# A change to a kernel

A Trainium2 kernel in raw Bass. Each change is traced through the code before it is run; then its result is given, and at the end why.

## The inputs

From the reference program:

~~~python
kernel_name = 'mk_gnn_resnorm_d4_gnn_r64_3a9c32'
~~~

The reference program's inputs, by name, type and shape:

~~~text
x: float32 [100000, 32]
src: int32 [25000]
dst: int32 [25000]
edge_type_86: int32 [25000]
edge_weight: float32 [25000]
L1_gnn_w: float32 [4, 32, 32]
L1_gnn_fc_w: float32 [1, 64]
L1_gnn_fc_b: float32 [1]
L1_gnn_bias: float32 [32]
L2_gnn_weight: float32 [16, 32, 32]
L2_gnn_w_comp: float32 [86, 16]
L2_gnn_self_loop_weight: float32 [32, 32]
L2_gnn_A1_w: float32 [32, 32]
L2_gnn_A1_b: float32 [32]
L2_gnn_A2_w: float32 [32, 32]
L2_gnn_A2_b: float32 [32]
L2_gnn_rel_emb: float32 [86, 32]
~~~

## The kernel

This version passes the check below. Parts that the changes do not touch are left out, as marked.

~~~python
from contextlib import ExitStack, contextmanager
import concourse.bass as bass
from concourse import mybir
ALU = mybir.AluOpType
ACT = mybir.ActivationFunctionType
AX = mybir.AxisListType
F32 = mybir.dt.float32
F16 = mybir.dt.float16
BF16 = mybir.dt.bfloat16
I32 = mybir.dt.int32
P = 128
BIG = 1.0e30
EPS = 1e-5
class Steps:
    def __init__(self, eng, sem, trips=None):
        self.eng, self.sem, self.n, self.off, self.trips, self.dyn = eng, sem, 0, None, trips, 0
    def plus(self, a, b):
        return b if a is None else a + b
    def do(self, ins):
        ins.then_inc(self.sem, 1)
        self.n += 1
    def wait(self, behind=0):
        v = self.off
        if self.dyn:
            v = self.plus(v, self.trips * self.dyn)
        self.eng.wait_ge(self.sem, self.plus(v, self.n - behind))
    def seq(self, ins):
        self.do(ins)
        self.wait()
# ... lines 30 to 47 left out
def gnn_resnorm(nc, x, src, dst, etype, eweight, w1, fc_w, fc_b, bias1, w2, w_comp, w_self, A1w, A1b, A2w, A2b,
                rel_emb, out):
    N, D = x.shape
    E = src.shape[0]
    T = -(-E // P)
    EP = P * T
# ... lines 54 to 57 left out
    NB_COL = 256
    NA_CH = -(-(N + 1) // (NB_COL * P))
    HB_COL = 784
    HH = HB_COL // 2
    HA_CH = -(-(N + 1) // (HB_COL * P))
    NT_ROWS = HA_CH * P * HB_COL
    CU = 4
# ... lines 65 to 78 stand in the diff
    OOB = 2 * N
    NODE_P = 125
    NROWS = N // NODE_P
    CH = 20
    CR = NROWS // CH
    GT = 4
    NG = T // GT
    assert K_STEPS - 4 == ROUNDS - 1 and T % (2 * U) == 0 and T % GT == 0 and D == 32 and NROWS % CH == 0 and NG % 2 == 1
    ctx = ExitStack()
    with ctx:
# ... lines 89 to 95 stand in the diff
        list_d = [nc.dram_tensor("sums_by_list0", (ZROW + 1, TW), F32).ap(),
                  nc.dram_tensor("sums_by_list1", (ZROW + 1, D), F32).ap()]
        pay_d = nc.dram_tensor("payload", (ZROW + 1, 4), F32).ap()
# ... lines 99 to 106 stand in the diff
        RB = sb("RB", [P, T * RW])
# ... lines 108 to 117 stand in the diff
        e_f = lambda name: sb(name, [P, T], F32)
        srci, dsti, etyi = e_i("srci"), e_i("dsti"), e_i("etyi")
# ... lines 120 to 126 stand in the diff
        xsi, xdi = e_i("xsi"), e_i("xdi")
        act0 = e_f("act0")
        osi, odi = xsi, etyi
        c1, c2, c3, ginf = e_f("c1"), e_f("c2"), e_f("c3"), b_s
        t1w = sb("t1w", [P, CW])[:, :]
        vq = wide_f("posf")
        posf = vq[:, 0:T]
        qi, ti = sb("qi", [P, LW], I32), sb("ti", [P, LW], I32)
        dmask, dfirst, dend = e_f("dmask"), e_f("dfirst"), e_f("dend")
        t1c, t2c, t3 = wide_f("t1"), wide_f("t2"), e_f("t3")
        t1, t2 = t1c[:, 0:T], t2c[:, 0:T]
        iota_h = sb("iota_h", [P, NA_CH * P], F16)
        ident = sb("ident", [P, P])
# ... lines 140 to 211 left out
        bdy, bdm = sb("bdy", [P, GT * D]), sb("bdm", [P, GT * D])
# ... lines 213 to 224 left out
        xt = sb("xt", [P, 2, P])
# ... lines 226 to 228 left out
        xg = sb("xg", [P, 2, P])
# ... lines 230 to 232 left out
        car = sb("car", [P, D])
        tl = sb("tl", [P, D])
        RC = 2 * U
# ... lines 236 to 239 left out
        nxs = (sb("nx", [P, CR * D])[:, :], YW[:, at + GT * P:at + GT * P + CR * D])
        assert at + GT * P + CR * D <= CW * D
# ... lines 242 to 247 stand in the diff
        s_in = sem("edges_loaded")
        s_w = sem("weights_loaded")
        s_bd = sem("basis_weights_loaded")
        s_zr = sem("zero_row_set")
        s_ztab = sem("zero_rows_written")
        s_const = sem("pool_constants_ready")
# ... lines 254 to 259 left out
        s_tick = [sem(f"tick_{e}") for e in ("pool", "act", "dve", "pe", "sp")]
# ... lines 261 to 280 left out
        s_tail = sem("tails_ready")
        s_carry = sem("carries_ready")
        s_tab = sem("table_tile_ready")
        s_tabw = sem("table_written")
# ... lines 285 to 295 left out
        s_x1, s_x1w = sem("x1_ready"), [sem(f"x1_{side}_written") for side in ("dst", "src")]
        s_srt = [sem(f"sorted_{side}_staged") for side in ("dst", "src")]
        s_sget = [[sem(f"sorted_{side}_landed{h}") for h in range(2)] for side in ("dst", "src")]
        s_gw = sem("single_attention_written")
        s_sort, s_dup = sem("sorted_steps"), sem("repeated_attention_ready")
# ... lines 301 to 307 stand in the diff
        s_wb = sem("blocks_built")
        s_ei = sem("exponentials_wanted")
# ... lines 310 to 318 left out
        s_fst, s_fget = sem("list_rows_staged"), [sem(f"list_rows_landed{h}") for h in range(2)]
# ... lines 320 to 340 left out
        s_rmm = sem("relation_rows_ready")
        s_rcp = sem("relation_rows_copied")
# ... lines 343 to 349 stand in the diff
        dense = lambda a, w: a[0:EP, :].rearrange("(p t) d -> p (t d)", t=T)
        PASS_OUT_DST = 0
# ... lines 352 to 359 left out
        def list_dma(pool, v, n, a, b, w, table, scatter=False):
            with pool.Fori(0, n) as i:
                for h in range(2):
                    pool.wait_ge(s_lslot[v], i * 2 + (list_slot_count(a, b, n) + h))
                    pool.sem_inc(s_tick[0], 1)
                    for j in range(CU):
                        off = bass.IndirectOffsetOnAxis(ap=cidx[:, h, j:j + 1], axis=0)
                        row = cring[:, h, j * w:(j + 1) * w]
# ... lines 368 to 410 left out
        def _(sp):
# ... lines 412 to 416 left out
            sp.dma_start(relf[0:NR, NB:RW], rel_emb).then_inc(s_w, 16)
# ... lines 418 to 428 left out
            sp.dma_start(b_fcb[:, :], fc_b.partition_broadcast(P)).then_inc(s_w, 16)
            for j in range(4):
# ... lines 431 to 444 stand in the diff
                flat = tab[0:ZROW, :].rearrange("(p j) w -> p (j w)", p=P)
                width = CW * tab.shape[1]
                for at_ in range(0, width, width // 2):
                    sp.dma_start(flat[:, at_:at_ + width // 2], RB[:, 0:width // 2]).then_inc(s_expzw, 16)
# ... lines 449 to 455 left out
            def node_store(c, b=0):
                sp.wait_ge(s_nok, c + 1)
                sp.sem_inc(s_tick[4], 1)
                sp.dma_start(node_rows(out, c), nxs[b][0:NODE_P, :]).then_inc(s_nout, 16)
            def node_stored(c):
                sp.wait_ge(s_nout, c * 16 + 16)
                sp.sem_inc(s_tick[4], 1)
# ... lines 463 to 469 left out
            with sp.Fori(0, CH // 2 - 1) as m:
                for b in range(2):
# ... lines 472 to 481 stand in the diff
            def write_list(v, n, tile, w, k=0):
                sp.wait_ge(s_ltab[v], k + 1)
                sp.sem_inc(s_tick[4], 1)
# ... lines 485 to 489 left out
            n0 = sp.value_load(trips_i[0][0:1, 0:1], min_val=1, max_val=CW // (2 * CU))
# ... lines 491 to 495 left out
            write_list(1, n1, SW, D)
            with sp.Fori(0, K_STEPS - 4) as k:
# ... lines 498 to 504 stand in the diff
                sp.wait_ge(s_pput[h], nd * (16 * CU))
                sp.sem_inc(s_tick[4], 1)
# ... lines 507 to 514 stand in the diff
            for h in range(2):
                sp.wait_ge(s_tput[h], ns * (16 * CU))
# ... lines 517 to 528 stand in the diff
            pool.memset(ones[:, :], 1.0).then_inc(s_const, 1)
            pool.memset(up[:, :], 1.0).then_inc(s_const, 1)
            pool.memset(low[:, :], 1.0).then_inc(s_const, 1)
            pool.iota(iota_h[:, :], pattern=[[1, NA_CH * P]], base=0, channel_multiplier=0,
                      allow_small_or_imprecise_dtypes=True).then_inc(s_const, 1)
            pool.wait_ge(s_const, 5)
            pool.affine_select(out=ident[:, :], in_=ident[:, :], compare_op=ALU.not_equal, fill=1.0, base=0,
                               pattern=[[-1, P]], channel_multiplier=1).then_inc(s_const, 1)
            pool.affine_select(out=up[:, :], in_=up[:, :], compare_op=ALU.is_gt, fill=0.0, base=0,
                               pattern=[[1, P]], channel_multiplier=-1).then_inc(s_const, 1)
            pool.affine_select(out=low[:, :], in_=low[:, :], compare_op=ALU.is_gt, fill=0.0, base=0,
                               pattern=[[-1, P]], channel_multiplier=1).then_inc(s_const, 1)
            pool.iota(iota_w, pattern=[[1, HB_COL]], base=0, channel_multiplier=0,
                      allow_small_or_imprecise_dtypes=True).then_inc(s_const, 1)
            pool.iota(ramp_c[:, :], pattern=[[-1, LW]], base=CW, channel_multiplier=0,
                      allow_small_or_imprecise_dtypes=True).then_inc(s_const, 1)
            pool.iota(pb[:, 0:1], pattern=[[1, 1]], base=0, channel_multiplier=CW,
                      allow_small_or_imprecise_dtypes=True).then_inc(s_const, 1)
            pool.iota(pneg[:, :], pattern=[[1, 1]], base=0, channel_multiplier=-1,
                      allow_small_or_imprecise_dtypes=True).then_inc(s_const, 1)
            pool.iota(pb[:, 1:2], pattern=[[1, 1]], base=CW, channel_multiplier=T,
                      allow_small_or_imprecise_dtypes=True).then_inc(s_const, 1)
            pool.wait_ge(s_ids, 1)
            gather_edges(pool, x[:, :], xsi, XS, D, s_xs)
# ... lines 553 to 559 stand in the diff
            pool.wait_ge(s_fullw, 16)
            list_dma(pool, 0, n0, 0, 0, TW, full_d[:, :])
# ... lines 562 to 565 left out
            pool.wait_ge(s_ltabw[0], n0 * 16)
            pool.sem_inc(s_tick[0], 1)
            def fetch_rows(n, idx, table, dest, staged_s, landed_s, k=0):
                width = 2 * CU * D
                get0, step0 = (n * (16 * CU), n * 4) if k else (0, 0)
                def take(h, at_, landed):
                    pool.wait_ge(landed_s[h], landed)
                    pool.sem_inc(s_tick[0], 1)
                    pool.tensor_copy(out=dest[:, bass.ds(at_, CU * D)], in_=ring[:, h, 0:CU * D]).then_inc(staged_s, 1)
                def issue(h, i, staged):
                    pool.tensor_copy(out=aidx[:, h, 0:CU], in_=idx[:, bass.ds(i * (2 * CU) + h * CU, CU)]
                                     ).then_inc(staged_s, 1)
                    pool.wait_ge(staged_s, staged)
                    pool.sem_inc(s_tick[0], 1)
                    for j in range(CU):
                        pool.indirect_dma_start(out=ring_row(h, j, D), out_offset=None, in_=table,
                                                in_offset=bass.IndirectOffsetOnAxis(ap=aidx[:, h, j:j + 1], axis=0)
                                                ).then_inc(landed_s[h], 16)
                plus = lambda a, b: a + b if k else b
                for h in range(2):
                    issue(h, 0, plus(step0, h + 1))
                with pool.Fori(1, n) as i:
                    for h in range(2):
                        take(h, i * width + (h * CU * D - width), plus(get0, i * (16 * CU)))
                        issue(h, i, plus(step0, i * 4 + 2 * h))
                for h in range(2):
                    take(h, n * width + (h * CU * D - width), n * (16 * CU * (k + 1)))
# ... lines 593 to 609 left out
            def put_rest(trip, first, n, put_s):
                with pool.Fori(first, n) as i:
                    trip(i)
                for h in range(2):
                    pool.wait_ge(put_s[h], n * (16 * CU))
                    pool.sem_inc(s_tick[0], 1)
# ... lines 616 to 625 left out
            for k in range(K_STEPS - 3):
                pool.wait_ge(s_ltabw[1], n1 * (16 * (k + 1)))
                pool.sem_inc(s_tick[0], 1)
                list_dma(pool, 1, n1, k + 2, k + 2, D, list_d[1][:, :])
                if k + 1 < STEP_PUTS:
# ... lines 631 to 649 stand in the diff
                        pool.wait_ge(s_aput[h], i * (16 * CU))
                        pool.sem_inc(s_tick[0], 1)
# ... lines 652 to 654 left out
                    pool.sem_inc(s_tick[0], 1)
# ... lines 656 to 659 left out
                for h in range(2):
                    pool.wait_ge(s_aget[h], i * (16 * CU) + 16 * CU)
                    pool.sem_inc(s_tick[0], 1)
                    for j in range(CU):
                        pool.indirect_dma_start(out=attd_d[:, :], out_offset=bass.IndirectOffsetOnAxis(
                            ap=aidx[:, h, CU + j:CU + j + 1], axis=0), in_=ring_row(h, j, D), in_offset=None,
                            bounds_check=EP - 1, oob_is_err=False).then_inc(s_aput[h], 16)
# ... lines 667 to 670 left out
            for h in range(2):
                pool.wait_ge(s_aput[h], m0 * (16 * CU))
                pool.sem_inc(s_tick[0], 1)
# ... lines 674 to 676 left out
            for h in range(2):
                pool.wait_ge(s_aput[h], n0 * (16 * CU))
                pool.sem_inc(s_tick[0], 1)
            put_rows(ns, qi, SA, D, att_d[:, :], s_dset, s_dput, EP - 1)
            def out_src_slot(n, b):
                pool.wait_ge(s_oslot, n + 1)
                pool.sem_inc(s_tick[0], 1)
# ... lines 684 to 687 left out
            pool.wait_ge(s_nout, 16 * CH)
# ... lines 689 to 695 stand in the diff
            pool.indirect_dma_start(out=out[:, :], out_offset=bass.IndirectOffsetOnAxis(ap=cidx[:, 0, 0:1], axis=0),
# ... lines 697 to 699 left out
            for b in range(2):
                pool.wait_ge(s_oland[b], 16 * U * ROUNDS)
            for h in range(2):
                pool.wait_ge(s_land[h], land_count(PASS_OUT_DST, ROUNDS - 1))
        def bc3(ap, n):
            return ap.unsqueeze(2).to_broadcast([ap.shape[0], ap.shape[1], n])
# ... lines 706 to 708 left out
        def _(dve):
# ... lines 710 to 969 left out
            def expand(t3_, bits=range(7, -1, -1)):
# ... lines 971 to 978 stand in the diff
            dve.wait_ge(s_nout, 16 * CH)
# ... lines 980 to 1002 left out
            nd, ns = (dve.value_load(trips_i[v][0:1, 0:1], min_val=1, max_val=CW // (2 * CU)) for v in (2, 3))
# ... lines 1004 to 1029 left out
            pos, row = lkey[:, 0:CW], lval[:, 0:CW]
# ... lines 1031 to 1037 left out
                                          op1=ALU.mult))
            st.do(V.tensor_scalar(drow[:, 0:T], row[:, 0:T], float(OOB), None, ALU.add))
# ... lines 1040 to 1045 stand in the diff
            expand(posf[:, :].unsqueeze(2))
            st.seq(V.scalar_tensor_tensor(out=posf[:, :], in0=posf[:, :], scalar=-1.0, in1=t1[:, :], op0=ALU.add,
# ... lines 1048 to 1067 left out
            def carries():
                dve.sem_inc(s_tail, 1)
# ... lines 1070 to 1077 stand in the diff
                if enter:
# ... lines 1079 to 1092 stand in the diff
                st.do(V.tensor_scalar(t2[:, :], t2[:, :], t1[:, T - 1:T], None, ALU.mult))
                st.wait()
# ... lines 1095 to 1103 stand in the diff
                st.do(V.tensor_scalar(ends[:, 0:T - 1], mask[:, 1:T], -1.0, 1.0, ALU.mult, ALU.add))
                st.do(V.tensor_reduce(tm[:, :], fcar[:, :], AX.X, ALU.max))
# ... lines 1106 to 1118 left out
            def chunk(t, i, w=D):
                return t[:, bass.ds(i * (RC * w), RC * w)].rearrange("p (t d) -> p t d", d=w)
            cols2 = lambda t, i: t[:, bass.ds(i * RC, RC)]
            def norm_chunk(tiles, i, sq_area=None):
# ... lines 1123 to 1143 left out
                for m, t in enumerate(tiles):
                    st.do(V.tensor_tensor(chunk(t, i), chunk(t, i), bc3(part(roots, m), D), ALU.mult))
                st.wait()
# ... lines 1147 to 1153 stand in the diff
                    st.seq(V.tensor_reduce(mean, chunk(t, i), AX.X, ALU.add))
                    st.seq(V.scalar_tensor_tensor(out=chunk(t, i), in0=bc3(mean, D), scalar=-1.0 / D, in1=chunk(t, i),
                                                  op0=ALU.mult, op1=ALU.add))
                    dve.sem_inc(s_sqw, 1)
                def variance(i):
                    dve.wait_ge(s_sqr, sq0 + i + 1)
                    st.seq(V.tensor_reduce(halves_[i % 2], areas[i % 2].rearrange("p (t d) -> p t d", d=D), AX.X, ALU.add))
                    dve.sem_inc(s_rtw, 1)
                def scale(i):
                    dve.wait_ge(s_rtr, rt0 + i + 1)
                    st.seq(V.reciprocal(inv, halves_[i % 2]))
                    st.do(V.tensor_tensor(chunk(t, i), chunk(t, i), bc3(inv, D), ALU.mult))
                    if both:
                        st.seq(V.reciprocal(all_roots[i % 2], all_roots[i % 2]))
                        st.do(V.tensor_tensor(cols2(rr, i), all_roots[i % 2], halves_[i % 2], ALU.mult))
                    st.wait()
                    last_ops(i)
                for i in range(ROUNDS + 2):
                    if i < ROUNDS:
                        center(i)
                    if i >= 2:
                        scale(i - 2)
                    if 1 <= i <= ROUNDS:
                        variance(i - 1)
# ... lines 1178 to 1184 stand in the diff
                st.do(V.memset(lkey, 0.0))
                st.do(V.memset(lval, 0.0))
# ... lines 1187 to 1460 left out
            for i in range(3, ROUNDS):
                first_parts(i)
# ... lines 1463 to 1485 stand in the diff
                out=chunk(XD, i), in0=chunk(XD, i), scalar=1 + ALPHA, in1=chunk(S, i), op0=ALU.mult, op1=ALU.add)), none)
            dve.sem_inc(s_x1, 1)
            i4 = e4w[:, :].rearrange("p (j w) -> p j w", w=4)
# ... lines 1489 to 1495 left out
            st.do(V.tensor_scalar(qi[:, 0:CW], t1c[:, :], float(ZROW), None, ALU.add))
            st.do(V.memset(ti[:, CW:LW], OOB))
# ... lines 1498 to 1508 stand in the diff
                dve.sem_inc(tick, 1)
# ... lines 1510 to 1573 left out
            def add_first(scale):
                with sg.trip_loop(2) as i:
                    e = sq_p[:, 0:2 * CU * D].rearrange("p (t d) -> p t d", d=D)
                    rows = SA[:, bass.ds(i * (2 * CU * D), 2 * CU * D)].rearrange("p (t d) -> p t d", d=D)
# ... lines 1578 to 1580 left out
                    sg.seq(V.tensor_tensor(rows, rows, e, ALU.add))
                    dve.sem_inc(tick, 1)
# ... lines 1583 to 1588 stand in the diff
                st.seq(V.tensor_scalar(hi, chunk(XS, i), 0.0, None, ALU.add))
                st.seq(V.tensor_tensor(lo, chunk(XS, i), hi, ALU.subtract))
# ... lines 1591 to 1654 left out
            dve.wait_ge(s_rcp, NG + 1)
            with st.loop(ROUNDS, 1 + 13 * RG) as i:
                relation_groups(i)
            dve.wait_ge(s_self, NG + 2)
# ... lines 1659 to 1664 left out
            st.seq(V.tensor_tensor(S[:, :], S[:, :], Y[:, :], ALU.add))
            st.seq(V.tensor_scalar(S[:, :], S[:, :], 0.0, None, ALU.max))
# ... lines 1667 to 1673 stand in the diff
                norm_chunk((XD,), i, sq_area=sq_s)
            held, row, rowsq, heldx = c3, y4[:, 0, :], y4[:, 1, :], cidx[:, 0, 0:1]
# ... lines 1676 to 1678 left out
            st.seq(V.tensor_reduce(tm[:, :], t2[:, :], AX.X, ALU.add))
# ... lines 1680 to 1686 stand in the diff
                    return V.tensor_scalar(ridx[:, h, :], cols(idx, i, h), 0.0, None, ALU.add)
                return fill
            def out_dst(i):
# ... lines 1690 to 1696 left out
                if not isinstance(i, int):
                    last = S[:, bass.ds(i * (RC * D) - D, D)]
# ... lines 1699 to 1724 left out
        def _(act):
            A = nc.scalar
# ... lines 1727 to 1764 left out
            def norm_acts(t, areas, between=None, both=False):
                sq0, rt0 = nsquare[0], nroot[0]
                for i in range(ROUNDS + 1):
                    if i < ROUNDS:
                        act.wait_ge(s_sqw, sq0 + i + 1)
                        A.activation(areas[i % 2], t[:, i * RC * D:(i + 1) * RC * D], ACT.Square).then_inc(s_sqr, 1)
                    if i:
                        half = roots[:, ((i - 1) % 2) * RC:((i - 1) % 2 + 1) * RC]
                        act.wait_ge(s_rtw, rt0 + i)
                        if both:
                            A.activation(all_roots[(i - 1) % 2], half, ACT.Sqrt, scale=ROOTS["all"][0] / D,
                                         bias=eps_t["all"][:, 0:1])
                        A.activation(half, half, ACT.Sqrt, scale=ROOTS["norm"][0] / D,
                                     bias=eps_t["norm"][:, 0:1]).then_inc(s_rtr, 1)
                        if between:
                            between(i - 1)
                nsquare[0] += ROUNDS
                nroot[0] += ROUNDS
            def copy_transposed(i, b):
                act.wait_ge(s_ohT, i + 1)
                act.sem_inc(tick, 1)
                for k in range(2):
                    last = A.activation(ohaT[b][:, 2 * k:2 * k + 2, :].rearrange("p j n -> p (j n)"),
# ... lines 1788 to 1792 left out
            with act.Fori(0, nd) as k:
                for b in range(2):
# ... lines 1795 to 1797 left out
                    for m in range(2):
                        last = A.activation(rhi[1 - b][:, 2 * m:2 * m + 2, :].rearrange("p c n -> p (c n)"),
                                            bank[m][:, :], ACT.Copy)
                    last.then_inc(s_rhi, 1)
# ... lines 1802 to 1804 left out
            A.activation(t2[:, :], t2[:, :], ACT.Sqrt).then_inc(s_sro, 1)
# ... lines 1806 to 1808 left out
            n0 = act.value_load(trips_i[0][0:1, 0:1], min_val=1, max_val=CW // (2 * CU))
            act.wait_ge(s_ltabw[0], n0 * 16)
            act.sem_inc(tick, 1)
            A.activation(RB[:, 0:T * D], YW[:, 0:T * D], ACT.Copy).then_inc(s_val0, 1)
# ... lines 1813 to 1843 stand in the diff
                act.sem_inc(tick, 1)
# ... lines 1845 to 1848 left out
                A.activation(xg[:, j % 2, :].rearrange("p (t d) -> p t d", d=D), edges_g(t3_, g),
                             ACT.Copy).then_inc(s_stg[k], 1)
            act.wait_ge(s_ei, 1)
            A.activation(z4w[:, :], z4w[:, :], ACT.Exp).then_inc(s_eo, 1)
            act.wait_ge(s_trips[3], 1)
            ns = act.value_load(trips_i[3][0:1, 0:1], min_val=1, max_val=CW // (2 * CU))
# ... lines 1855 to 1916 left out
        def _(pe):
# ... lines 1918 to 1962 left out
            def rank_counts(i, b):
# ... lines 1964 to 1973 left out
                for j in range(4):
                    g = bank[5 + j // 2][:, (j % 2) * NB_COL:(j % 2 + 1) * NB_COL]
                    for c in range(NA_CH):
                        for m, part in enumerate((rhi, rlo)):
                            last = M.matmul(g, ohaT[b][:, j, c * P:(c + 1) * P], part[b][:, c, :],
# ... lines 1979 to 2011 left out
            with pe.Fori(0, K_STEPS - 4) as k:
                pe.wait_ge(s_tail, k + (n_carry + 1))
                pe.sem_inc(tick, 1)
                M.matmul(bank[7][:, 0:D], dcar[:, :], tl[:, :], start=True, stop=True).then_inc(s_carry, 1)
            n_carry += K_STEPS - 4
            carry(dcar, D)
# ... lines 2018 to 2039 stand in the diff
                last = M.transpose(bank[4][:, h * P:(h + 1) * P], tl[:, h:h + 1].to_broadcast([P, P]), ident[:, :])
            last.then_inc(s_tr, 1)
# ... lines 2042 to 2045 left out
            ns = pe.value_load(trips_i[3][0:1, 0:1], min_val=1, max_val=CW // (2 * CU))
            pe.sem_inc(s_dxtp, 2)
            pe.sem_inc(s_dhp, 2)
            with pe.Fori(0, ns) as k:
                for b in range(2):
# ... lines 2051 to 2053 left out
                    M.transpose(bank[b][:, 0:P], xg[:, b, :], ident[:, :]).then_inc(s_dxtp, 1)
# ... lines 2055 to 2060 left out
            def relation_row(g):
                pe.wait_ge(s_rcp, g + 1)
                pe.sem_inc(tick, 1)
                for c in range(GT):
                    last = M.transpose(bank[0][:, 0:256].bitcast(F16)[:, c * P:(c + 1) * P],
# ... lines 2066 to 2069 left out
                for c in range(GT):
                    for k in range(3):
                        last = M.matmul(bank[1][:, c * RW:(c + 1) * RW], ohr[:, c * P:(c + 1) * P], rel3[:, k, :],
# ... lines 2073 to 2134 left out
~~~

## The check

Each version is built for the chip and then run in the instruction-level simulator with its race detector on. The run must end, and the outputs must be finite and agree with the reference within bounds. A version can fail by a data race, a semaphore race, a deadlock, NaN or inf, wrong values, a read of memory that it has not written, or a refusal by the build. The simulator fills memory that was never written with NaN and refuses most reads of bytes that still belong to an earlier tile.

## Change 1, to the kernel above

~~~diff
--- before.py
+++ after.py
@@ -65,14 +65,14 @@
     CW = 200
     LW = CW + 2 * CU
     TW = D + 4
-    ZERO_DMAS = 13
+    ZERO_DMAS = 11
     ZROW = P * CW
     U = 14
     ROUNDS = T // (2 * U)
     LAND = 16 * U
     RW = 48
     MAGIC = 12582912.0
-    PAIRS = 17
+    SINGLES = 13
     STEP_PUTS = 6
     K_STEPS = 10
     ALPHA = 0.1
@@ -89,7 +89,6 @@
         sb = lambda name, shape, dt=F32: ctx.enter_context(nc.sbuf_tensor(name, shape, dt))
         sem = lambda name: ctx.enter_context(nc.semaphore(name))
         nt_d = nc.dram_tensor("node_table", (NT_ROWS, 4), F32).ap()
-        agg_d = nc.dram_tensor("appnp_table", (ZROW + 1, D), F32).ap()
         att_d = nc.dram_tensor("attention_table", (ZROW + 1, D), F32).ap()
         rgcn_d = nc.dram_tensor("rgcn_table", (ZROW + 1, D), F32).ap()
         full_d = nc.dram_tensor("sums_by_edge", (ZROW + 1, TW), F32).ap()
@@ -99,8 +98,9 @@
         exp_d = nc.dram_tensor("list1_values_by_edge", (EP, D), F32).ap()
         attd_d = nc.dram_tensor("attention_by_edge", (EP, D), F32).ap()
         inv_d = nc.dram_tensor("repeated_edges_by_src", (P * CW, 4), F32).ap()
-        x1_d = [nc.dram_tensor(f"x1_{side}_by_edge", (ZROW + 1, D), F32).ap() for side in ("dst", "src")]
+        x1_d = nc.dram_tensor("x1_by_edge", (ZROW + 1 + EP, D), F32).ap()
         bank = [ctx.enter_context(nc.psum_tensor(f"bank{i}", [P, 512], F32)) for i in range(8)]
+        pmask, pfirst, pend = bank[3][:, 0:256], bank[3][:, 256:512], bank[2][:, 0:256]
         XS = sb("XS", [P, T * D])
         XD, YW, SW = sb("XD", [P, T * D]), sb("YW", [P, CW * D]), sb("SW", [P, CW * D])
         Y, S = YW[:, 0:T * D], SW[:, 0:T * D]
@@ -108,10 +108,12 @@
         RC0 = 2 * U
         v3 = lambda t, w=D: t.rearrange("p (t d) -> p t d", d=w)
         XS3, XD3, Y3, S3 = v3(XS[:, :]), v3(XD[:, :]), v3(Y[:, :]), v3(S[:, :])
-        SRD, SRS = RB[:, 0:CW * D], SW[:, 0:CW * D]
+        SRD, SRS = RB[:, 0:CW * D], YW[:, 0:CW * D]
         SA = YW[:, 0:CW * D]
         sq_n = [RB[:, CW * D + b * RC0 * D:CW * D + (b + 1) * RC0 * D] for b in range(2)]
-        assert CW * D + 2 * RC0 * D <= T * RW
+        XT0 = CW * D + 2 * RC0 * D
+        xt4 = [RB[:, XT0 + b * 512:XT0 + (b + 1) * 512] for b in range(2)]
+        assert XT0 + 2 * 512 <= T * RW
         ring = sb("ring", [P, 2, U * D])
         ridx = sb("ridx", [P, 2, U], I32)
         e_i = lambda name: sb(name, [P, T], I32)
@@ -120,7 +122,7 @@
         ew = e_f("ew")
         srcf, dstf = e_f("srcf"), e_f("dstf")
         rows0 = sb("rows0", [P, LW], I32)
-        tmpi, moved, bitw = rows0[:, 0:T], dsti, srci
+        tmpi, moved = rows0[:, 0:T], dsti
         wide_f = lambda name: sb(name, [P, CW])
         smask, sfirst, send, ks = wide_f("a_s"), wide_f("b_s"), wide_f("a_d"), wide_f("b_d")
         a_s, b_s, a_d, b_d = (t[:, 0:T] for t in (smask, sfirst, send, ks))
@@ -242,6 +244,7 @@
         nr1 = roots[:, 0:CR]
         nsq3 = v3(nsq)
         dupay, drow = nxs[0][:, 0:CW * 4], nxs[0][:, CW * 4:CW * 4 + LW].bitcast(I32)
+        si = drow
         assert CW * 4 + LW <= CR * D
         sq_p = prods[:, :, :].rearrange("p a b -> p (a b)")
         s_pad = sem("padding_set")
@@ -301,7 +304,8 @@
         s_dset, s_dput = sem("repeated_attention_staged"), [sem(f"repeated_attention_written{h}") for h in range(2)]
         s_tset, s_tput = sem("repeated_targets_staged"), [sem(f"repeated_targets_written{h}") for h in range(2)]
         s_al = sem("attention_loaded")
-        s_sstg, s_sxtp, s_sxtc = sem("single_staged"), sem("single_transposed"), sem("single_copied")
+        s_sxtp, s_sxtc = sem("single_transposed"), sem("single_copied")
+        s_listed = sem("listed_x1_rows_merged")
         s_shp, s_sgo = sem("single_products_ready"), sem("single_products_copied")
         s_dstg, s_dxtp, s_dxtc = sem("sorted_group_staged"), sem("sorted_group_transposed"), sem("sorted_group_copied")
         s_dhp, s_dhpu = sem("head_products_ready"), sem("head_products_used")
@@ -343,7 +347,8 @@
         s_msg, s_msgu = sem("basis_products_ready"), sem("basis_products_used")
         NODE_STEPS = 14
         ROWS_AHEAD = 4
-        assert CH % 2 == 0 and NG == 2 * (PAIRS + ROUNDS) + 1 == 7 * ROUNDS
+        assert CH % 2 == 0 and NG == 7 * ROUNDS == 4 * (SINGLES - 1) + 1 and SINGLES <= 2 * ROUNDS
+        single_groups = [range(4 * k, min(4 * k + 4, NG)) for k in range(SINGLES)]
         block = ctx.enter_context(nc.Block())
         edges = lambda a: a[0:(P - 1) * T].rearrange("(p t) -> p t", t=T)
         edges_last = lambda a: a[(P - 1) * T:E].rearrange("(p t) -> p t", p=1)
@@ -431,14 +436,14 @@
                 sp.dma_start(wf[32 * j:32 * j + 32, :].rearrange("i (b o) -> i b o", b=NB),
                              w2.rearrange("b i o -> i b o")).then_inc(s_bd, 16)
             sp.wait_ge(s_zr, 1)
-            for tab in (agg_d, att_d, rgcn_d, full_d, *list_d, *x1_d):
+            for tab in (att_d, rgcn_d, full_d, *list_d, x1_d):
                 sp.dma_start(tab[ZROW:ZROW + 1, :], zrow[0:1, 0:tab.shape[1]]).then_inc(s_ztab, 16)
             sp.dma_start(pay_d[ZROW:ZROW + 1, :], zrow4[:, :]).then_inc(s_ztab, 16)
             sp.wait_ge(s_expz, 1)
             sp.dma_start(inv_d.rearrange("(p j) w -> p (j w)", p=P), nxs[0][:, 0:CW * 4]).then_inc(s_expzw, 16)
             for tab in (exp_d, attd_d):
                 sp.dma_start(dense(tab, D), RB[:, 0:T * D]).then_inc(s_expzw, 16)
-            for tab in (agg_d, att_d, rgcn_d, full_d, *x1_d):
+            for tab in (att_d, rgcn_d, full_d, x1_d):
                 gap = (ZROW - EP) * tab.shape[1] // P
                 sp.dma_start(tab[EP:ZROW, :].rearrange("(p r) w -> p (r w)", p=P), RB[:, 0:gap]).then_inc(s_expzw, 16)
             for tab in list_d:
@@ -472,10 +477,6 @@
                     node_next(m * 2 + b, b)
             for b in range(2):
                 node_next(CH - 2 + b, b, None)
-            def write_table(tab, n, k=0):
-                sp.wait_ge(s_tab, k + n)
-                sp.sem_inc(s_tick[4], 1)
-                sp.dma_start(dense(tab, D), S[:, :]).then_inc(s_tabw, 16)
             wide = lambda tab, w, n: tab[0:P * n, :].rearrange("(p j) w -> p (j w)", p=P)
             sp.wait_ge(s_full, 1)
             sp.dma_start(wide(full_d, TW, T), RB[:, 0:T * TW]).then_inc(s_fullw, 16)
@@ -498,7 +499,6 @@
                 write_list(1, n1, SW, D, k + 1)
             sp.wait_ge(s_exp, 1)
             sp.dma_start(Y, dense(exp_d, D)).then_inc(s_expl, 16)
-            write_table(agg_d, 1)
             sp.wait_ge(s_trips[2], 1)
             nd = sp.value_load(trips_i[4][0:1, 0:1], min_val=1, max_val=CW // (2 * CU))
             for h in range(2):
@@ -507,8 +507,9 @@
             sp.dma_start(e4w[:, :], inv_d.rearrange("(p j) w -> p (j w)", p=P)).then_inc(s_invl, 16)
             for k, rows in enumerate((XD, XS)):
                 sp.wait_ge(s_x1, k + 1)
-                sp.dma_start(dense(x1_d[k], D), rows[:, :]).then_inc(s_x1w[k], 16)
-            sp.wait_ge(s_sgo, NG + 2)
+                at_ = k * (ZROW + 1)
+                sp.dma_start(x1_d[at_:at_ + EP, :].rearrange("(p t) d -> p (t d)", t=T), rows[:, :]).then_inc(s_x1w[k], 16)
+            sp.wait_ge(s_sgo, SINGLES)
             sp.dma_start(dense(att_d, D), S[:, :]).then_inc(s_gw, 16)
             sp.wait_ge(s_trips[3], 1)
             ns = sp.value_load(trips_i[3][0:1, 0:1], min_val=1, max_val=CW // (2 * CU))
@@ -517,12 +518,14 @@
                 sp.sem_inc(s_tick[4], 1)
                 sp.wait_ge(s_aput[h], n0 * (16 * CU))
                 sp.sem_inc(s_tick[4], 1)
+            sp.wait_ge(s_listed, 1)
             sp.dma_start(S[:, :], dense(attd_d, D)).then_inc(s_attl, 16)
             for h in range(2):
                 sp.wait_ge(s_dput[h], ns * (16 * CU))
                 sp.sem_inc(s_tick[4], 1)
             sp.dma_start(Y, dense(att_d, D)).then_inc(s_al, 16)
-            write_table(rgcn_d, 2)
+            sp.wait_ge(s_tab, 1)
+            sp.dma_start(dense(rgcn_d, D), S[:, :]).then_inc(s_tabw, 16)
         @block.gpsimd
         def _(pool):
             pool.memset(ident[:, :], 0.0).then_inc(s_const, 1)
@@ -553,7 +556,7 @@
             pool.wait_ge(s_ntw, 16 * HA_CH)
             gather_edges(pool, nt_d[:, :], srci, S, 4, s_ns)
             gather_edges(pool, x[:, :], xdi, XD, D, s_xd)
-            pool.wait_ge(s_ztab, 16 * 9)
+            pool.wait_ge(s_ztab, 16 * 7)
             pool.wait_ge(s_expzw, 16 * ZERO_DMAS)
             pool.wait_ge(s_trips[0], 1)
             n0 = pool.value_load(trips_i[0][0:1, 0:1], min_val=1, max_val=CW // (2 * CU))
@@ -631,19 +634,15 @@
                     put_dup(k + 1)
             list_dma(pool, 1, n1, K_STEPS - 1, K_STEPS - 1, D, exp_d[:, :], scatter=True)
             put_rest(put_dup, STEP_PUTS, nd, s_pput)
-            pool.wait_ge(s_tab, 1)
-            pool.memset(SRD, 0.0).then_inc(s_const, 1)
-            pool.wait_ge(s_tabw, 16)
-            fetch_rows(n0, rows0, agg_d[:, :], YW, s_fst, s_fget)
             pool.wait_ge(s_trips[3], 1)
             ns = pool.value_load(trips_i[3][0:1, 0:1], min_val=1, max_val=CW // (2 * CU))
             pool.wait_ge(s_qi, 1)
-            pool.wait_ge(s_const, 14)
             pool.wait_ge(s_x1w[0], 16)
-            fetch_rows(ns, qi, x1_d[0][:, :], SRD, s_srt[0], s_sget[0])
+            fetch_rows(ns, qi, x1_d[0:ZROW + 1, :], SRD, s_srt[0], s_sget[0])
+            pool.wait_ge(s_x1w[1], 16)
+            fetch_rows(ns, si, x1_d[:, :], SRS, s_srt[1], s_sget[1])
             pool.wait_ge(s_gw, 16)
-            pool.wait_ge(s_x1w[1], 16)
-            fetch_rows(ns, qi, x1_d[1][:, :], SRS, s_srt[1], s_sget[1])
+            fetch_rows(n0, rows0, x1_d[0:ZROW + 1, :], SW, s_fst, s_fget)
             def att_trip(i, first=False):
                 for h in range(2):
                     if not first:
@@ -689,7 +688,7 @@
             with pool.Fori(0, ROUNDS) as k:
                 for b in range(2):
                     out_src_slot(k * 2 + b, b)
-            pool.wait_ge(s_tabw, 32)
+            pool.wait_ge(s_tabw, 16)
             fetch_rows(n0, rows0, rgcn_d[:, :], YW, s_fst, s_fget, 1)
             dma_pass(pool, PASS_OUT_DST, D, out[:, :], scatter=True, limit=N - 1)
             pool.wait_ge(s_held, 1)
@@ -971,8 +970,9 @@
                 back = lambda ap: ap[:, ::-1, :]
                 for b in bits:
                     n, w = 1 << b, t3_.shape[2]
-                    st.seq(V.tensor_scalar(bitw[:, n:T], moved[:, n:T], b, 1, ALU.logical_shift_right, ALU.bitwise_and))
-                    st.seq(V.copy_predicated(back(t3_[:, n:T, :]), back(bitw[:, n:T].unsqueeze(2).to_broadcast(
+                    bitp = pmask.bitcast(I32)
+                    st.seq(V.tensor_scalar(bitp[:, n:T], moved[:, n:T], b, 1, ALU.logical_shift_right, ALU.bitwise_and))
+                    st.seq(V.copy_predicated(back(t3_[:, n:T, :]), back(bitp[:, n:T].unsqueeze(2).to_broadcast(
                         [P, T - n, w])), back(t3_[:, 0:T - n, :])))
             d4 = dupay.rearrange("p (j w) -> p j w", w=4)
             dve.wait_ge(s_ns, 16 * T)
@@ -1040,6 +1040,11 @@
             st.seq(V.scalar_tensor_tensor(out=pos[:, 0:T], in0=d4[:, 0:T, 0], scalar=float(-OOB), in1=posf[:, :], op0=ALU.add,
                                           op1=ALU.mult))
             st.do(V.tensor_scalar(d4[:, 0:T, 2], pos[:, 0:T], float(OOB), None, ALU.add))
+            st.do(V.tensor_scalar(row[:, 0:T], d4[:, 0:T, 0], float(ZROW), None, ALU.is_equal))
+            st.wait()
+            st.seq(V.scalar_tensor_tensor(out=row[:, 0:T], in0=t3[:, :], scalar=1.0, in1=row[:, 0:T], op0=ALU.add,
+                                          op1=ALU.mult))
+            st.seq(V.tensor_tensor(d4[:, 0:T, 3], d4[:, 0:T, 0], row[:, 0:T], ALU.add))
             st.do(V.tensor_copy(d4[:, 0:T, 0], t3[:, :]))
             st.wait()
             dve.sem_inc(s_dupr, 1)
@@ -1070,8 +1075,11 @@
                 ncarry[0] += 1
                 dve.wait_ge(s_carry, ncarry[0])
             def segment_sums(src3, dst3, width, mask, first, T=T, enter=None):
+                st.do(V.tensor_copy(pmask[:, 0:T], mask[:, :]))
+                st.do(V.tensor_copy(pfirst[:, 0:T], first[:, :]))
+                st.wait()
                 for d in range(width):
-                    st.do(V.tensor_tensor_scan(dst3[:, :, d], mask[:, :], src3[:, :, d], 0.0, ALU.mult, ALU.add))
+                    st.do(V.tensor_tensor_scan(dst3[:, :, d], pmask[:, 0:T], src3[:, :, d], 0.0, ALU.mult, ALU.add))
                 st.wait()
                 st.seq(V.tensor_scalar(tl[:, 0:width], dst3[:, T - 1, :], 0.0, None, ALU.add))
                 carries()
@@ -1079,14 +1087,17 @@
                     return enter(first)
                 st.seq(V.tensor_copy(car[:, 0:width], bank[7][:, 0:width]))
                 for d in range(width):
-                    st.do(V.scalar_tensor_tensor(out=dst3[:, :, d], in0=first[:, :], scalar=car[:, d:d + 1],
+                    st.do(V.scalar_tensor_tensor(out=dst3[:, :, d], in0=pfirst[:, 0:T], scalar=car[:, d:d + 1],
                                                  in1=dst3[:, :, d], op0=ALU.mult, op1=ALU.add))
                 st.wait()
             def spread_back(t3_, width, mask_end, key, T=T, t1=t1, t2=t2, enter=None):
-                st.seq(V.tensor_scalar(t1[:, :], mask_end[:, :], -1.0, 1.0, ALU.mult, ALU.add))
-                st.seq(V.tensor_tensor(t3_, t3_, bc3(mask_end[:, :], width), ALU.mult))
+                st.do(V.tensor_scalar(t1[:, :], mask_end[:, :], -1.0, 1.0, ALU.mult, ALU.add))
+                st.do(V.tensor_scalar(pmask[:, 0:T], mask_end[:, :], -1.0, 1.0, ALU.mult, ALU.add))
+                st.seq(V.tensor_copy(pend[:, 0:T], mask_end[:, :]))
+                st.seq(V.tensor_tensor(t3_, t3_, bc3(pend[:, 0:T], width), ALU.mult))
                 for d in range(width):
-                    st.do(V.tensor_tensor_scan(t3_[:, ::-1, d], t1[:, ::-1], t3_[:, ::-1, d], 0.0, ALU.mult, ALU.add))
+                    st.do(V.tensor_tensor_scan(t3_[:, ::-1, d], pmask[:, 0:T][:, ::-1], t3_[:, ::-1, d], 0.0, ALU.mult,
+                                               ALU.add))
                 st.do(V.tensor_scalar(t2[:, :], key[:, :], key[:, T - 1:T], None, ALU.is_equal))
                 st.wait()
                 st.do(V.tensor_scalar(tl[:, 0:width], t3_[:, 0, :], 0.0, None, ALU.add))
@@ -1095,9 +1106,10 @@
                 carries()
                 if enter:
                     return enter(t2)
+                st.do(V.tensor_copy(pfirst[:, 0:T], t2[:, :]))
                 st.seq(V.tensor_copy(car[:, 0:width], bank[7][:, 0:width]))
                 for d in range(width):
-                    st.do(V.scalar_tensor_tensor(out=t3_[:, :, d], in0=t2[:, :], scalar=car[:, d:d + 1],
+                    st.do(V.scalar_tensor_tensor(out=t3_[:, :, d], in0=pfirst[:, 0:T], scalar=car[:, d:d + 1],
                                                  in1=t3_[:, :, d], op0=ALU.mult, op1=ALU.add))
                 st.wait()
             def segment_ends(mask, fcar, ends, T=T):
@@ -1147,7 +1159,7 @@
             nsquare, nroot = [0], [0]
             def norm_run(t, areas, first_ops, last_ops, both=False):
                 halves_ = [roots[:, b * RC:(b + 1) * RC] for b in range(2)]
-                inv, mean = tl[:, 0:RC], car[:, 0:RC]
+                inv, mean = bank[2][:, 256:256 + RC], bank[2][:, 256 + RC:256 + 2 * RC]
                 sq0, rt0 = nsquare[0], nroot[0]
                 def center(i):
                     first_ops(i)
@@ -1178,7 +1190,6 @@
                 nsquare[0] += ROUNDS
                 nroot[0] += ROUNDS
             none = lambda i: None
-            st.do(V.tensor_copy(t3[:, :], t2[:, :]))
             st.wait()
             def make_list(v, act, n, to_row, stride):
                 cs = Steps(dve, s_lst[v], list_trips(v, act, n))
@@ -1463,23 +1474,18 @@
             dve.wait_ge(s_expl, 16)
             st.seq(V.tensor_tensor(Y, Y, RB[:, 0:T * D], ALU.add))
             segment_sums(Y3, S3, D, dmask, dfirst)
-            dve.sem_inc(s_tab, 1)
             def spread_sums():
                 dve.wait_ge(s_mm, 1)
                 st.seq(V.tensor_copy(u_all[:, :], bank[6][:, 0:2 * NH * D]))
-                st.seq(V.reciprocal(t2[:, :], t3[:, :]))
-                st.seq(V.tensor_tensor(c1[:, :], c1[:, :], t2[:, :], ALU.mult))
-                st.seq(V.tensor_tensor(c1[:, :], c1[:, :], act0[:, :], ALU.mult))
                 dve.wait_ge(s_sro, 2)
                 st.seq(V.reciprocal(c3[:, :], c3[:, :]))
-                st.seq(V.tensor_scalar(c3[:, :], c3[:, :], 1.0 - ALPHA, None, ALU.mult))
-                dve.wait_ge(s_tabw, 16)
                 spread_back(S3, D, dend, dstf)
-                st.seq(V.tensor_tensor(S3, S3, bc3(c3[:, :], D), ALU.mult))
-            def listed_rows(m):
+                st.seq(V.tensor_scalar(pend[:, 0:T], c3[:, :], 1.0 - ALPHA, None, ALU.mult))
+                st.seq(V.tensor_tensor(S3, S3, bc3(pend[:, 0:T], D), ALU.mult))
+            def listed_rows(m, rows3):
                 dve.wait_ge(s_fst, trips0 * (4 * m))
                 dve.sem_inc(tick, 1)
-                expand(Y3)
+                expand(rows3)
             dve.wait_ge(s_xd, 16 * T)
             spread_sums()
             norm_run(XD, sq_n, lambda i: st.seq(V.scalar_tensor_tensor(
@@ -1498,11 +1504,12 @@
             st.seq(V.scalar_tensor_tensor(out=t2c[:, :], in0=i4[:, :, 2], scalar=float(-OOB), in1=vq[:, :], op0=ALU.add,
                                           op1=ALU.mult))
             st.seq(V.tensor_scalar(ti[:, 0:CW], t2c[:, :], float(OOB), None, ALU.add))
+            st.do(V.memset(si[:, CW:LW], ZROW))
+            st.seq(V.scalar_tensor_tensor(out=t1c[:, :], in0=i4[:, :, 3], scalar=float(-ZROW), in1=vq[:, :], op0=ALU.add,
+                                          op1=ALU.mult))
+            st.seq(V.tensor_scalar(si[:, 0:CW], t1c[:, :], float(ZROW), None, ALU.add))
             dve.sem_inc(s_qi, 1)
-            listed_rows(1)
-            st.seq(V.tensor_tensor(Y3, Y3, bc3(c1[:, :], D), ALU.mult))
-            st.seq(V.scalar_tensor_tensor(out=XS[:, :], in0=XS[:, :], scalar=1 + ALPHA, in1=Y, op0=ALU.mult, op1=ALU.add))
-            norm_run(XS, sq_n, none, none)
+            norm_run(XS, sq_n, lambda i: st.seq(V.tensor_scalar(chunk(XS, i), chunk(XS, i), 1 + ALPHA, None, ALU.mult)), none)
             dve.sem_inc(s_x1, 1)
             def logits(rows, k, z):
                 dve.wait_ge(s_srt[1 - k], ns * 4)
@@ -1583,6 +1590,10 @@
             segment_sums(SA3, SA3, D, smask, sfirst, T=CW, enter=add_first)
             spread_back(SA3, D, send, ks, T=CW, t1=t1c, t2=t2c, enter=add_first)
             dve.sem_inc(s_dup, 1)
+            st.seq(V.tensor_copy(pend[:, 0:T], act0[:, :]))
+            listed_rows(1, S3)
+            st.seq(V.copy_predicated(XS3, bc3(pend.bitcast(I32)[:, 0:T], D), S3))
+            dve.sem_inc(s_listed, 1)
             sq_2 = (sq_p[:, 0:RC * D], nxs[0][:, 0:RC * D])
             def parts16(i):
                 hi, lo = (chunk16(i)[:, :, k, :] for k in range(2))
@@ -1667,7 +1678,7 @@
             dve.sem_inc(s_tab, 1)
             def table_read():
                 dve.wait_ge(s_oslot, 2 * ROUNDS)
-                dve.wait_ge(s_tabw, 32)
+                dve.wait_ge(s_tabw, 16)
             table_read()
             with st.loop(ROUNDS, 1 + 8) as i:
                 st.seq(V.tensor_tensor(chunk(XD, i), chunk(XD, i), chunk(S, i), ALU.add))
@@ -1680,7 +1691,7 @@
             st.do(V.tensor_scalar(heldx, tm[:, :], float(OOB), None, ALU.add))
             st.seq(V.tensor_tensor(t3[:, :], dend[:, :], held[:, :], ALU.subtract))
             out_rows(dstf, t3, odi)
-            listed_rows(2)
+            listed_rows(2, Y3)
             def out_fill(rows, idx):
                 def fill(i, h):
                     V.tensor_scalar(slot(h), cols(rows, i, h, D), 0.0, None, ALU.add)
@@ -1813,31 +1824,21 @@
             act.wait_ge(s_sri, 2)
             A.activation(c3[:, :], c3[:, :], ACT.Sqrt).then_inc(s_sro, 1)
             norm_acts(XD, sq_n)
-            act.wait_ge(s_x1, 1)
-            act.sem_inc(s_sxtc, 2)
-            act.sem_inc(s_sgo, 2)
-            def single_stage(g, b):
-                act.wait_ge(s_sxtp, g + 1)
-                act.sem_inc(tick, 1)
-                A.activation(xg[:, b, :], XD[:, bass.ds(g * (GT * D), GT * D)], ACT.Copy).then_inc(s_sstg, 1)
-            def single_copy(g, b):
-                act.wait_ge(s_sxtp, g + 3)
-                act.wait_ge(s_shp, g + 1)
-                act.sem_inc(tick, 1)
-                A.activation(xt[:, b, :], bank[b][:, 0:P], ACT.Copy).then_inc(s_sxtc, 1)
-            def single_out(g, b):
-                act.wait_ge(s_shp, g + 3)
-                act.sem_inc(tick, 1)
-                A.activation(S[:, bass.ds(g * (GT * D), GT * D)], bank[6 + b][:, 0:P], ACT.Copy).then_inc(s_sgo, 1)
-            def single_pair(k):
-                for work in (single_stage, single_copy, single_out):
-                    for b in range(2):
-                        work(k * 2 + b, b)
-            with act.Fori(0, PAIRS) as k:
-                single_pair(k)
-            norm_acts(XS, sq_n, lambda k: single_pair(k + PAIRS))
-            for work in (single_stage, single_copy, single_out):
-                work(NG - 1, 0)
+            def single_copy(k):
+                n = len(single_groups[k]) * P
+                act.wait_ge(s_sxtp, k + 1)
+                A.activation(xt4[k % 2][:, 0:n], bank[k % 2][:, 0:n], ACT.Copy).then_inc(s_sxtc, 1)
+            def single_out(k):
+                n = len(single_groups[k]) * P
+                act.wait_ge(s_shp, k + 1)
+                A.activation(S[:, 4 * k * P:4 * k * P + n], bank[6 + k % 2][:, 0:n], ACT.Copy).then_inc(s_sgo, 1)
+            def singles(i):
+                for k in (2 * i, 2 * i + 1):
+                    if k < SINGLES:
+                        single_copy(k)
+                    if 1 <= k <= SINGLES:
+                        single_out(k - 1)
+            norm_acts(XS, sq_n, singles)
             edges_g = lambda t3_, g: t3_[:, bass.ds(g * GT, GT), 0:D]
             def stage(k, t3_, g, j):
                 act.wait_ge(s_xtp[k], free(g, j))
@@ -2018,22 +2019,26 @@
             pe.wait_ge(s_wb, 1)
             M.matmul(bank[6][:, 0:2 * NH * D], ones[0:D, :], udiag[:, :], start=True, stop=True).then_inc(s_mm, 1)
             carry(dbak, D)
-            pe.sem_inc(s_sxtp, 2)
-            pe.sem_inc(s_shp, 2)
-            def single_groups(k, n):
-                for b in range(n):
-                    pe.wait_ge(s_sstg, k * 2 + (b + 1))
-                    pe.wait_ge(s_sxtc, k * 2 + (b + 1))
-                    pe.sem_inc(tick, 1)
-                    M.transpose(bank[b][:, 0:P], xg[:, b, :], ident[:, :]).then_inc(s_sxtp, 1)
-                for b in range(n):
-                    pe.wait_ge(s_sxtc, k * 2 + (b + 3))
-                    pe.wait_ge(s_sgo, k * 2 + (b + 1))
-                    pe.sem_inc(tick, 1)
-                    M.matmul(bank[6 + b][:, 0:P], xt[:, b, :], bdm[:, :], start=True, stop=True).then_inc(s_shp, 1)
-            with pe.Fori(0, PAIRS + ROUNDS) as k:
-                single_groups(k, 2)
-            single_groups(PAIRS + ROUNDS, 1)
+            def single_transposes(k):
+                if k >= 2:
+                    pe.wait_ge(s_sxtc, k - 1)
+                for j, g in enumerate(single_groups[k]):
+                    last = M.transpose(bank[k % 2][:, j * P:(j + 1) * P], XD[:, g * P:(g + 1) * P], ident[:, :])
+                last.then_inc(s_sxtp, 1)
+            def single_products(k):
+                pe.wait_ge(s_sxtc, k + 1)
+                if k >= 2:
+                    pe.wait_ge(s_sgo, k - 1)
+                for j, g in enumerate(single_groups[k]):
+                    last = M.matmul(bank[6 + k % 2][:, j * P:(j + 1) * P], xt4[k % 2][:, j * P:(j + 1) * P], bdm[:, :],
+                                    start=True, stop=True)
+                last.then_inc(s_shp, 1)
+            pe.wait_ge(s_x1, 1)
+            single_transposes(0)
+            for k in range(SINGLES):
+                if k + 1 < SINGLES:
+                    single_transposes(k + 1)
+                single_products(k)
             key_rows(7)
             pe.wait_ge(s_trw, 8)
             for h in range(NH):
~~~

### Trace

1. Hunks in order.
   - Constants: `ZERO_DMAS` 13→11, `SINGLES = 13`.
   - DRAM: `agg_d` dropped, the two `x1_d` tables become one of `ZROW + 1 + EP` rows.
   - PSUM: `pmask`, `pfirst` in bank 3; `pend`, `inv`, `mean` in bank 2.
   - SBUF: `SRS` moves to YW, `xt4` is put in RB, `bitw` goes, `si = drow`.
   - Semaphores: `s_sstg` goes, `s_listed` comes, `s_tab`/`s_tabw` drop one use.
   - SP: table zeroing, x1 stores, waits on `s_sgo`, `s_listed`.
   - Pool: the SRD memset goes, and the order of fetches is new.
   - DVE: payload column 3, scans through PSUM masks, norm scratch, `si`, no src aggregation, listed x1 rows merged into XS.
   - ACT and PE: single products in 13 batches.

2. Sizes. NG = 7·ROUNDS and ROUNDS = T/28, while NG = 4·12+1 = 49. So T = 196, ROUNDS = 7, EP = 25088, CW = 200, ZROW = 25600. `single_groups` has twelve of 4 and one of 1. `XT0` = 6400+1792 = 8192, and 8192+1024 = 9216 ≤ 196·48 = 9408. Masks of 200 columns fit 256 columns, and `mean` ends at column 312 of bank 2.

3. Zero DMAs: inv 1, exp and attd 2, four gap writes, two halves for each of two list tables 4, giving 11. Zero rows: att, rgcn, full, two lists, x1 and pay give 7, matching `16 * 7`. The gap width for x1 is 512·32/128 = 128. Rows 25601 to 50688 are all written by the second x1 store.

4. Can the fetch of dst rows meet the second x1 store? The first uses `x1_d[0:ZROW + 1, :]`, the second starts at 25601, so they are disjoint. The `si` fetch over the whole table follows `s_x1w[1]`.

5. Are single batches guarded?
   - PE issues T0, then T(k+1), P(k). T2 waits `s_sxtc` 1, so copy 0 has left bank 0. P(2) waits `s_sgo` 1, so out 0 has left bank 6.
   - ACT copy(2) overwrites `xt4[0]`; before it came out(0), which waited `s_shp` 1, so P(0) had read it.
   - Middle, k = 7: T7 waits `s_sxtc` 6, P7 waits `s_sxtc` 8 and `s_sgo` 6.
   - Last: T12 waits 11, P12 waits `s_sxtc` 13 and `s_sgo` 11. Callbacks 0..6 run k = 0..13: copies 0..12, outs 0..12. `s_sgo` ends at 13, SP's value.

6. Deadlock in `norm_acts(XS, sq_n, singles)`? PE needs only `s_x1` 1, raised after the XD norm and before the XS norm. ACT raises `s_rtr` before each callback. The chain advances.

7. S, XD, banks 6 and 7: DVE's reads of S for the XD norm, of `bank[6]` for `u_all` and of `bank[7]` for `car` precede the first `s_x1`. Single outputs follow it through PE. Outs 11 and 12 may trail P12. The shown max transpose goes to bank 4, and ACT reaches its `Exp` only after those outs. The body of `key_rows` is left out.

8. SRS in YW. DVE's reads of Y in `segment_sums` end before the first `s_x1`, and Pool passes `s_qi` and `s_x1w` before writing YW. SA is the same bytes. Products that fill SA are staged by ACT after `s_ei`, which the logits precede; the staged operand's lines are left out, but the single form takes XD, the dst side, so SRD in RB fits.

9. The SRD memset is gone. RB columns 0 to 7056 were read by the `full_d` store, so they hold written values, and Pool's write follows DVE's `Y + RB` through `s_qi`. No other printed wait needs `s_const` 14; the remaining increments total 13. Columns past ns·8 now hold finite stale values. SRS had no memset before either, so a logit tail there already had to be tolerated, though the loop bounds are left out.

10. `si` lives in `nxs[0]` columns 800 to 1008. Its old readers are the payload puts; SP waits `s_pput` before loading `e4w`, and i4 comes from that load. The memset and the final `st.seq` are complete before `s_qi`. `sq_2` covers columns 0 to 896 and overlaps, but is used after the logits, which wait `s_srt`, hence after the index copies.

11. Values of `si`: with no matching dst row the index is `ZROW + t3 + 1`, the row of edge t3 in the src half, at most 50688, exact in fp32. Otherwise it is `d4[..., 0]`, a dst row of the same node. A node that is some edge's dst has the same x1 there; one that is none has zero aggregate, so norm((1+ALPHA)·x) is right. The default ZROW in column 0 is set in lines left out. `i4[..., 3]` is masked by vq as the others are.

12. Merge: `fetch_rows(n0, rows0, ..., SW)` waits `s_gw`, so S has been stored. DVE waits `s_fst` n0·4, expands in S, and writes XS where act0 is 1.0, nonzero as an int. SP loads S only after `s_listed`. The XS store had landed before `s_srt[1]` could rise. Later `listed_rows(2, Y3)` waits 8·n0, which the second fetch gives.

13. PSUM operands on VectorE: the Trainium skill's PSUM page allows one tensor input from PSUM and wants 4-byte writes.
   - The scan takes a mask from PSUM and data from SBUF; `scalar_tensor_tensor` takes `pfirst` or `mean` with SBUF `in1`.
   - `copy_predicated` takes the mask alone from PSUM.
   - All writes are F32 or I32. `st.seq` or `st.wait` stands between each mask write and its read: `pfirst` by `st.do`, then `seq` on car waits for both.

14. Banks 2 and 3 against PE: the same PSUM page makes any two engines on one bank × quadrant collide. Printed PE and ACT work near the norms uses banks 0, 1, 6, 7; carries use 7, the max 4, rank counts 5 and 6, relation rows 0 and 1. Uses of 2 and 3 stand in left-out lines; none is shown beside a mask.

15. `s_tab` now rises once, SP waits 1, Pool and DVE wait `s_tabw` 16. Nothing printed still wants 32.

16. Forecast: no printed line breaks. The riskiest new accesses are the masks in banks 2 and 3, closed only by the printed PE work staying on other banks, and the fetch of `si`, closed by `s_qi` and `s_x1w[1]`. A pass is expected, with a hidden bank user as the main doubt.

Verdict before the run: it passes the check (chance of passing: 70 in 100).

### Result

The version failed with a data race.

~~~text
PsumBankConflict: PSUM bank conflict (core 0): PE WRITE(bank7) and the earlier Activation READ(bank7) both use PSUM bank 7, partitions 0-31, and nothing orders them: the earlier instruction is Activation instruction #596 and engine PE is only synchronized with Activation instructions through #595.
Prior Instruction I-11069 : ACT Activation wait:S[single_products_ready]>=12 out=[dt.float32@SW_set+5632:[[6400, 128], [1, 512]]] in=[dt.float32@bank7_set:[[512, 128], [1, 512]], 0, 1, 0] func=ActivationFunctionType.Copy  update:S[single_products_copied]++1
Current Instruction I-12492 :  PE Matmult wait:S[tails_ready]>=14 out=[dt.float32@bank7_set:[[512, 128], [1, 4]]] in=[dt.float32@tl_set:[[32, 128], [1, 4]], dt.float32@sbak_set:[[128, 128], [1, 128]]] start_tensor_calc=True stop_tensor_calc=True tile_size=(128, 128) tile_position=(0, 0)  update:S[carries_ready]++1
~~~

## Trying a fix

PE `Matmult` I-12492, which waits `tails_ready` 14, writes four columns of bank 7 through `sbak`. The earlier ACT copy I-11069, instruction #596, reads bank 7 after `single_products_ready` 12, so it is `single_out(11)`. ACT issues copy 12, out 11, out 12. The last batch makes PE wait `s_sxtc` 13, which reaches only copy 12, and `s_sgo` 11, which covers outs 0 to 10. That fits synchronization through #595. The rewritten `single_products` loop ends without a wait for the last outs; step 7 let them trail but checked only the bank 4 transposes. Out 12, reading bank 6, is equally open. PE must count all 13 outs before `key_rows(7)`: one wait there covers both banks and every later PE write, whereas a wait at the carry would leave the left-out `key_rows` body unguarded.

~~~diff
--- before.py
+++ after.py
@@ -2040,4 +2040,5 @@
                     single_transposes(k + 1)
                 single_products(k)
+            pe.wait_ge(s_sgo, SINGLES)
             key_rows(7)
             pe.wait_ge(s_trw, 8)
~~~

`s_sgo` reaches 13 only after outs 0 to 12, so the wait orders the carry and later PE work behind the reads of banks 6 and 7. No cycle appears: batch 12 already needs copy 12 from the last norm callback, and out 12 needs only that batch's product. The run stopped before the merge of the listed rows and the relation work, so a left-out PE use of banks 2 or 3 beside the masks remains the main doubt. Chance of passing: 73 in 100.

The patched version passed the check.

The run confirms that waiting for all 13 outputs orders the reported pair; the patched version was not run on a chip. It cures the fault and keeps the batching. It gives up letting `key_rows(7)` start beside outs 11 and 12. That `key_rows` needed a guard is a guess at left-out lines. Step 7 checked not "only the bank 4 transposes": it also placed `Exp` after the outs. Nor must PE count all 13 outs for the reported pair: a count of 12 already covers out 11, the last read of bank 7. The thirteenth guards bank 6, on which no later PE write is printed.

## Why change 1 failed

The deciding rule is in both the message and the Trainium skill's PSUM page: two engines on one bank and quadrant must be ordered. Before the change, ACT issued out 47, the last bank 7 read, before copy 48, and PE waited for that copy.

On a chip, an actual overlap raises a collision error and spoils the read. Whether the two would overlap in time was not run.

The trace in hindsight. Step 7 went wrong. It noted that "Outs 11 and 12 may trail P12", then closed with the bank 4 transpose and the position of `Exp`, and left the body of `key_rows` open. Yet step 14 itself says "carries use 7", and the printed `carries()` and `M.matmul(bank[7][:, 0:D]` show that use. Neither step matched a later carry against the unwaited output.

Step 5's counts are right, but it checked reuse only inside the loop, not what its exit leaves open.

The removed code showed the difference. PE's last wait on `s_sxtc`, ≥ 51 with two pre-increments, covered copy 48 and so out 47 by ACT's FIFO order. Only out 48, on bank 6, stayed open. The new order puts copy 12 ahead of out 11, so the same kind of wait no longer covers bank 7.

Step 16 is false where it says that no printed line breaks. It named the mask banks and the `si` fetch as the riskiest accesses; the message names neither, and the patched version passed with both unchanged.

To carry over. When a pipelined PSUM loop is rebatched, list which reads of each bank the producer has not waited for at loop exit, and match them with its next write to that bank. Check whether a wait that covered the last read through queue order still follows it.
